# Start-up of the TensorE stream: filler transposes placed around the first layer-0 chunks

A Trainium2 kernel in raw Bass, reviewed for correctness before it was run.

## The reference

~~~python
import numpy as np
import jax
import jax.numpy as jnp
def _softmax(x, axis=-1):
    return jax.nn.softmax(x, axis=axis)
def _gelu(x):
    return jax.nn.gelu(x, approximate=True)
def _silu(x):
    return jax.nn.silu(x)
def _sigmoid(x):
    return jax.nn.sigmoid(x)
def _layernorm(x, axis=-1, eps=1e-05):
    m = jnp.mean(x, axis=axis, keepdims=True)
    v = jnp.var(x, axis=axis, keepdims=True)
    return (x - m) / jnp.sqrt(v + eps)
def _scatter_add(tgt, idx, src, axis=0):
    return tgt.at[idx].add(src)
def _segment_sum(src, seg, n):
    return jax.ops.segment_sum(src, seg, n)
kernel_name = 'mk_rec_standalone_d1_rec_r8_d56f49'
def setup_inputs(seed: int=0):
    np.random.seed(seed)
    _w = jnp.asarray
    def _rec_inputs():
        import jax
        import jax.numpy as jnp
        _rk = jax.random.key(seed)
        r_feature_vals = jax.random.uniform(jax.random.fold_in(_rk, 1), (1024, 39), jnp.float32, 0.0, 0.999994)
        r_feature_ids = jnp.stack([jax.random.randint(jax.random.fold_in(jax.random.fold_in(_rk, 2), 0), (1024,), 331, 999050, jnp.int32), jax.random.randint(jax.random.fold_in(jax.random.fold_in(_rk, 2), 1), (1024,), 18, 999393, jnp.int32), jax.random.randint(jax.random.fold_in(jax.random.fold_in(_rk, 2), 2), (1024,), 148, 999903, jnp.int32), jax.random.randint(jax.random.fold_in(jax.random.fold_in(_rk, 2), 3), (1024,), 200, 999114, jnp.int32), jax.random.randint(jax.random.fold_in(jax.random.fold_in(_rk, 2), 4), (1024,), 1, 999794, jnp.int32), jax.random.randint(jax.random.fold_in(jax.random.fold_in(_rk, 2), 5), (1024,), 1565, 999412, jnp.int32), jax.random.randint(jax.random.fold_in(jax.random.fold_in(_rk, 2), 6), (1024,), 6, 998490, jnp.int32), jax.random.randint(jax.random.fold_in(jax.random.fold_in(_rk, 2), 7), (1024,), 200, 999767, jnp.int32), jax.random.randint(jax.random.fold_in(jax.random.fold_in(_rk, 2), 8), (1024,), 81, 999567, jnp.int32), jax.random.randint(jax.random.fold_in(jax.random.fold_in(_rk, 2), 9), (1024,), 341, 999667, jnp.int32), jax.random.randint(jax.random.fold_in(jax.random.fold_in(_rk, 2), 10), (1024,), 145, 999142, jnp.int32), jax.random.randint(jax.random.fold_in(jax.random.fold_in(_rk, 2), 11), (1024,), 1013, 999756, jnp.int32), jax.random.randint(jax.random.fold_in(jax.random.fold_in(_rk, 2), 12), (1024,), 1554, 999549, jnp.int32), jax.random.randint(jax.random.fold_in(jax.random.fold_in(_rk, 2), 13), (1024,), 725, 999945, jnp.int32), jax.random.randint(jax.random.fold_in(jax.random.fold_in(_rk, 2), 14), (1024,), 3, 997894, jnp.int32), jax.random.randint(jax.random.fold_in(jax.random.fold_in(_rk, 2), 15), (1024,), 62, 999267, jnp.int32), jax.random.randint(jax.random.fold_in(jax.random.fold_in(_rk, 2), 16), (1024,), 71, 999716, jnp.int32), jax.random.randint(jax.random.fold_in(jax.random.fold_in(_rk, 2), 17), (1024,), 441, 999883, jnp.int32), jax.random.randint(jax.random.fold_in(jax.random.fold_in(_rk, 2), 18), (1024,), 1656, 999449, jnp.int32), jax.random.randint(jax.random.fold_in(jax.random.fold_in(_rk, 2), 19), (1024,), 564, 999303, jnp.int32), jax.random.randint(jax.random.fold_in(jax.random.fold_in(_rk, 2), 20), (1024,), 49, 999715, jnp.int32), jax.random.randint(jax.random.fold_in(jax.random.fold_in(_rk, 2), 21), (1024,), 158, 124841, jnp.int32), jax.random.randint(jax.random.fold_in(jax.random.fold_in(_rk, 2), 22), (1024,), 11, 999726, jnp.int32), jax.random.randint(jax.random.fold_in(jax.random.fold_in(_rk, 2), 23), (1024,), 1073, 999500, jnp.int32), jax.random.randint(jax.random.fold_in(jax.random.fold_in(_rk, 2), 24), (1024,), 29, 999811, jnp.int32), jax.random.randint(jax.random.fold_in(jax.random.fold_in(_rk, 2), 25), (1024,), 150, 124982, jnp.int32), jax.random.randint(jax.random.fold_in(jax.random.fold_in(_rk, 2), 26), (1024,), 770, 999483, jnp.int32), jax.random.randint(jax.random.fold_in(jax.random.fold_in(_rk, 2), 27), (1024,), 131, 999906, jnp.int32), jax.random.randint(jax.random.fold_in(jax.random.fold_in(_rk, 2), 28), (1024,), 1371, 998078, jnp.int32), jax.random.randint(jax.random.fold_in(jax.random.fold_in(_rk, 2), 29), (1024,), 433, 998972, jnp.int32), jax.random.randint(jax.random.fold_in(jax.random.fold_in(_rk, 2), 30), (1024,), 39, 124968, jnp.int32), jax.random.randint(jax.random.fold_in(jax.random.fold_in(_rk, 2), 31), (1024,), 275, 999919, jnp.int32), jax.random.randint(jax.random.fold_in(jax.random.fold_in(_rk, 2), 32), (1024,), 137, 999409, jnp.int32), jax.random.randint(jax.random.fold_in(jax.random.fold_in(_rk, 2), 33), (1024,), 171, 999404, jnp.int32), jax.random.randint(jax.random.fold_in(jax.random.fold_in(_rk, 2), 34), (1024,), 363, 999419, jnp.int32), jax.random.randint(jax.random.fold_in(jax.random.fold_in(_rk, 2), 35), (1024,), 136, 999338, jnp.int32), jax.random.randint(jax.random.fold_in(jax.random.fold_in(_rk, 2), 36), (1024,), 276, 999885, jnp.int32), jax.random.randint(jax.random.fold_in(jax.random.fold_in(_rk, 2), 37), (1024,), 444, 999830, jnp.int32), jax.random.randint(jax.random.fold_in(jax.random.fold_in(_rk, 2), 38), (1024,), 42, 999317, jnp.int32)], axis=1)
        return (r_feature_vals, r_feature_ids)
    r_feature_vals, r_feature_ids = _rec_inputs()
    def _L0_rec_setup():
        import jax, jax.numpy as jnp
        import numpy as np
        NUM_FEATURES = 125000
        EMB_DIM = 16
        NUM_FIELDS = 39
        CIN_SIZES = (200, 200, 200)
        DNN_SIZES = (400, 400)
        def _forward(feature_ids, feature_vals, emb, bias_emb, cin_W0, cin_b0, cin_W1, cin_b1, cin_W2, cin_b2, dnn_W0, dnn_b0, dnn_W1, dnn_b1, fc_W, fc_b):
            B = feature_ids.shape[0]
            inputs = emb[feature_ids] * feature_vals[:, :, None]
            input_biases = bias_emb[feature_ids][..., 0] * feature_vals
            Ws = (cin_W0, cin_W1, cin_W2)
            bs = (cin_b0, cin_b1, cin_b2)
            h = inputs
            finals = []
            n_layers = len(CIN_SIZES)
            for i in range(n_layers):
                size = CIN_SIZES[i]
                x = jnp.einsum('bhd,bmd->bhmd', h, inputs)
                x = x.reshape(B, -1, EMB_DIM)
                x = jnp.einsum('bcd,oc->bod', x, Ws[i]) + bs[i][None, :, None]
                x = jax.nn.relu(x)
                if i != n_layers - 1:
                    h, direct = (x[:, :size // 2], x[:, size // 2:])
                else:
                    direct = x
                finals.append(direct)
            cin_result = jnp.sum(jnp.concatenate(finals, axis=1), axis=-1)
            d = inputs.reshape(B, -1)
            d = jax.nn.relu(d @ dnn_W0.T + dnn_b0)
            d = jax.nn.relu(d @ dnn_W1.T + dnn_b1)
            out = (jnp.concatenate((cin_result, d), axis=1) @ fc_W.T + fc_b)[:, 0]
            return out + jnp.sum(input_biases, axis=1)
        key = jax.random.key(seed)
        ks = jax.random.split(key, 16)
        B = 256
        inp = {}
        inp['feature_ids'] = jax.random.randint(ks[0], (B, NUM_FIELDS), 0, NUM_FEATURES)
        inp['feature_vals'] = jax.random.uniform(ks[1], (B, NUM_FIELDS), dtype=jnp.float32)
        inp['emb'] = jax.random.normal(ks[2], (NUM_FEATURES, EMB_DIM), jnp.float32) * 0.02
        inp['bias_emb'] = jax.random.normal(ks[3], (NUM_FEATURES, 1), jnp.float32) * 0.02
        field_nums = [NUM_FIELDS]
        for i, size in enumerate(CIN_SIZES):
            cin_in = field_nums[-1] * NUM_FIELDS
            inp[f'cin_W{i}'] = jax.random.normal(ks[4 + i], (size, cin_in), jnp.float32) / np.sqrt(cin_in)
            inp[f'cin_b{i}'] = jnp.zeros((size,), jnp.float32)
            field_nums.append(size // 2 if i != len(CIN_SIZES) - 1 else size)
        last = NUM_FIELDS * EMB_DIM
        for i, size in enumerate(DNN_SIZES):
            inp[f'dnn_W{i}'] = jax.random.normal(ks[8 + i], (size, last), jnp.float32) / np.sqrt(last)
            inp[f'dnn_b{i}'] = jnp.zeros((size,), jnp.float32)
            last = size
        hidden_size = sum(CIN_SIZES[:-1]) // 2 + CIN_SIZES[-1]
        fc_in = hidden_size + DNN_SIZES[-1]
        inp['fc_W'] = jax.random.normal(ks[12], (1, fc_in), jnp.float32) / np.sqrt(fc_in)
        inp['fc_b'] = jnp.zeros((1,), jnp.float32)
        return inp
    _L0_rec_all = _L0_rec_setup()
    _L0_rec_in = {k: v for k, v in _L0_rec_all.items() if k in ('emb', 'bias_emb', 'cin_W0', 'cin_b0', 'cin_W1', 'cin_b1', 'cin_W2', 'cin_b2', 'dnn_W0', 'dnn_b0', 'dnn_W1', 'dnn_b1', 'fc_W', 'fc_b')}
    del _L0_rec_all
    return {'r_feature_vals': r_feature_vals, 'r_feature_ids': r_feature_ids, 'L0_rec_emb': _L0_rec_in['emb'], 'L0_rec_bias_emb': _L0_rec_in['bias_emb'], 'L0_rec_cin_W0': _L0_rec_in['cin_W0'], 'L0_rec_cin_b0': _L0_rec_in['cin_b0'], 'L0_rec_cin_W1': _L0_rec_in['cin_W1'], 'L0_rec_cin_b1': _L0_rec_in['cin_b1'], 'L0_rec_cin_W2': _L0_rec_in['cin_W2'], 'L0_rec_cin_b2': _L0_rec_in['cin_b2'], 'L0_rec_dnn_W0': _L0_rec_in['dnn_W0'], 'L0_rec_dnn_b0': _L0_rec_in['dnn_b0'], 'L0_rec_dnn_W1': _L0_rec_in['dnn_W1'], 'L0_rec_dnn_b1': _L0_rec_in['dnn_b1'], 'L0_rec_fc_W': _L0_rec_in['fc_W'], 'L0_rec_fc_b': _L0_rec_in['fc_b']}
def reference(r_feature_vals, r_feature_ids, L0_rec_emb, L0_rec_bias_emb, L0_rec_cin_W0, L0_rec_cin_b0, L0_rec_cin_W1, L0_rec_cin_b1, L0_rec_cin_W2, L0_rec_cin_b2, L0_rec_dnn_W0, L0_rec_dnn_b0, L0_rec_dnn_W1, L0_rec_dnn_b1, L0_rec_fc_W, L0_rec_fc_b):
    import jax
    import jax.numpy as jnp
    def _L0_rec_ref(feature_ids, feature_vals, emb, bias_emb, cin_W0, cin_b0, cin_W1, cin_b1, cin_W2, cin_b2, dnn_W0, dnn_b0, dnn_W1, dnn_b1, fc_W, fc_b):
        import jax, jax.numpy as jnp
        import numpy as np
        NUM_FEATURES = 125000
        EMB_DIM = 16
        NUM_FIELDS = 39
        CIN_SIZES = (200, 200, 200)
        DNN_SIZES = (400, 400)
        def _forward(feature_ids, feature_vals, emb, bias_emb, cin_W0, cin_b0, cin_W1, cin_b1, cin_W2, cin_b2, dnn_W0, dnn_b0, dnn_W1, dnn_b1, fc_W, fc_b):
            B = feature_ids.shape[0]
            inputs = emb[feature_ids] * feature_vals[:, :, None]
            input_biases = bias_emb[feature_ids][..., 0] * feature_vals
            Ws = (cin_W0, cin_W1, cin_W2)
            bs = (cin_b0, cin_b1, cin_b2)
            h = inputs
            finals = []
            n_layers = len(CIN_SIZES)
            for i in range(n_layers):
                size = CIN_SIZES[i]
                x = jnp.einsum('bhd,bmd->bhmd', h, inputs)
                x = x.reshape(B, -1, EMB_DIM)
                x = jnp.einsum('bcd,oc->bod', x, Ws[i]) + bs[i][None, :, None]
                x = jax.nn.relu(x)
                if i != n_layers - 1:
                    h, direct = (x[:, :size // 2], x[:, size // 2:])
                else:
                    direct = x
                finals.append(direct)
            cin_result = jnp.sum(jnp.concatenate(finals, axis=1), axis=-1)
            d = inputs.reshape(B, -1)
            d = jax.nn.relu(d @ dnn_W0.T + dnn_b0)
            d = jax.nn.relu(d @ dnn_W1.T + dnn_b1)
            out = (jnp.concatenate((cin_result, d), axis=1) @ fc_W.T + fc_b)[:, 0]
            return out + jnp.sum(input_biases, axis=1)
        return _forward(feature_ids, feature_vals, emb, bias_emb, cin_W0, cin_b0, cin_W1, cin_b1, cin_W2, cin_b2, dnn_W0, dnn_b0, dnn_W1, dnn_b1, fc_W, fc_b)
    y = _L0_rec_ref(r_feature_ids, r_feature_vals, L0_rec_emb, L0_rec_bias_emb, L0_rec_cin_W0, L0_rec_cin_b0, L0_rec_cin_W1, L0_rec_cin_b1, L0_rec_cin_W2, L0_rec_cin_b2, L0_rec_dnn_W0, L0_rec_dnn_b0, L0_rec_dnn_W1, L0_rec_dnn_b1, L0_rec_fc_W, L0_rec_fc_b)
    return y
_drawn_inputs = setup_inputs
def setup_inputs(seed=0):
    import zlib
    import numpy as np
    out = dict(_drawn_inputs(seed))
    spreads = {'L0_rec_cin_b0': (0.0, 0.611),
     'L0_rec_cin_b1': (0.0, 0.8),
     'L0_rec_cin_b2': (0.0, 0.8),
     'L0_rec_dnn_b0': (0.0, 2.0),
     'L0_rec_dnn_b1': (0.0, 2.0)}
    factors = {'r_feature_vals': 3.775,
     'L0_rec_emb': 8.0,
     'L0_rec_bias_emb': 27.976,
     'L0_rec_cin_W0': 8.0,
     'L0_rec_cin_W1': 8.0,
     'L0_rec_cin_W2': 8.0,
     'L0_rec_dnn_W0': 8.0,
     'L0_rec_dnn_W1': 8.0}
    for name, (base, spread) in spreads.items():
        noise = np.random.default_rng([zlib.crc32(name.encode()), seed]).standard_normal(out[name].shape)
        drawn = base * np.exp(spread * noise) if base else spread * noise
        out[name] = jnp.asarray(drawn.astype(out[name].dtype))
    for name, factor in factors.items():
        out[name] = (out[name] * factor).astype(out[name].dtype)
    return out
~~~

## The kernel before

This version passed the check below.

Parts that the change does not touch are left out, as marked.

~~~python
from contextlib import ExitStack
import concourse.bass as bass
from concourse import mybir
P = 128
BATCH = 1024
FIELDS = 39
DIM = 16
VOCAB = 125000
EMB_COLS = DIM + 1
OUTS = 200
HID = 100
DNN = 400
TILES = BATCH // P
CHUNKS = TILES * DIM
SHIFTS = FIELDS // 2 + 1
PAIRS = SHIFTS * FIELDS
K_LAYER = [PAIRS, HID * FIELDS, HID * FIELDS]
KT = [-(-(k + 1) // P) for k in K_LAYER]
COL0 = [2 * OUTS * sum(KT[:n]) for n in range(3)]
QUARTER = 32
H_QUARTER = HID // 4
Q_COLS = QUARTER * KT[1]
GROUP = 4
DENSE_K = [FIELDS * DIM, DNN]
ROWS = [[P] * k for k in KT] + [[min(P, k - t) for t in range(0, k, P)] for k in DENSE_K]
FIRST, SECOND = 3, 4
DKT = len(ROWS[FIRST]) + len(ROWS[SECOND])
EARLY = 4
# ... lines 29 to 31 left out
ALU = mybir.AluOpType
ACT = mybir.ActivationFunctionType
AX_X = mybir.AxisListType.X
H_MAIN = 96
M_MAIN = 31
M_ALL = 60
XT_COLS = 64
ONE = FIELDS
BLOCK_M = 8
LAST_T = KT[1] - 1
SPARE = 24
L0_ROWS = 3 * FIELDS
L0_SLOTS = KT[0] + 1
ORDER = [("P", 0), ("D", 0), ("D", 1), ("P", 1), ("D", 2), ("D", 3), ("P", 2), ("D", 4), ("D", 5), ("P", 3),
         ("D", 6), ("D", 7), ("P", 4), ("D", 8), ("D", 9), ("P", 5), ("D", 10), ("D", 11)]
LAST = CHUNKS - 1
PRING, DRING, BANKS = 3, 4, 3
# ... lines 49 to 77 left out
def rec_kernel(nc, x_store, vals, ids, table, w0_ab, w0_ba, w1, w2, d0, d0_b, d1, d1_b, fc_w, fc_b, out):
    with ExitStack() as ctx:
        def sb(name, shape, dt):
            return ctx.enter_context(nc.sbuf_tensor(name, shape, dt))
        def sem(name):
            return ctx.enter_context(nc.semaphore(name))
        W = sb("W", [P, 2 * OUTS * sum(KT)], F32R)
# ... lines 85 to 97 left out
        fbias = sb("fbias", [P, TILES * FIELDS], F32)
        ident = sb("ident", [P, P], F32)
        fcw = sb("fcw", [P, 2 * OUTS + DNN], F32)
        fcb = sb("fcb", [P, 1], F32)
# ... lines 102 to 117 left out
        NK = len(ROWS[FIRST])
# ... lines 119 to 132 left out
        D_PIECES = [(0, 3, D0_AT), (3, NK, D0_AT + 3 * DNN), (NK, NK + 2, 0), (NK + 2, DKT, 3 * BLOCK_M * P)]
# ... lines 134 to 137 left out
        acc = [ctx.enter_context(nc.psum_tensor(f"acc{n}", [P, 512], F32)) for n in range(3)]
        hrep = [ctx.enter_context(nc.psum_tensor(f"hrep{n + 1}", [P, 4, P], F32)) for n in range(2)]
        prod_d = [ctx.enter_context(nc.psum_tensor(f"prod_d{n}", [P, GROUP * P], F32)) for n in range(BANKS)]
        def dram(name, shape):
            return nc.dram_tensor(name, shape, F32, kind="Internal").ap()
# ... lines 143 to 167 left out
        s_idx = sem("idx_copied")
        s_gather = sem("rows_gathered")
        s_xin = sem("inputs_scaled")
        s_xt = sem("inputs_turned")
# ... lines 172 to 218 left out
        ODD = KT[1] - 3
        BLOCK_SEM = [32, 32, 32, 64]
        PIECES = [[(0, KT[0])]] + 2 * [[(8, 16), (0, 8), (16, 24), (24, ODD), (ODD, KT[1])]]
        W_DONE = [1, 6, 11]
        LIN_DMAS = [2, 8, 8]
        W_DMAS = [7, 13, 13]
# ... lines 225 to 229 left out
        W_NEEDED = [{("P", 0): (s_wlo, 1)},
# ... lines 231 to 401 left out
        def _(pool):
# ... lines 403 to 408 left out
            def gather(m):
                nc.gpsimd.indirect_dma_start(
                    out=raw[:, m * EMB_COLS:(m + 1) * EMB_COLS], out_offset=None, in_=table,
                    in_offset=bass.IndirectOffsetOnAxis(ap=idx[:, m:m + 1], axis=0)).then_inc(s_gather, 16)
            def scale(tile, reuse):
                pool.wait_ge(s_gather, tile * (16 * FIELDS) + 16 * FIELDS)
                waited()
                if reuse:
                    pool.wait_ge(s_xt, tile)
                    waited()
                rows = raw[:].rearrange("p (m d) -> p d m", d=EMB_COLS)
                v = val[:, bass.ds(tile * FIELDS, FIELDS)]
                more = M_ALL - FIELDS
                nc.gpsimd.tensor_tensor(xin[:, :, 0:FIELDS], rows[:, 0:DIM, :],
                                        v.unsqueeze(1).broadcast_to([P, DIM, FIELDS]), ALU.mult).then_inc(s_xin, 1)
                nc.gpsimd.tensor_tensor(xin[:, :, FIELDS:M_ALL], rows[:, 0:DIM, 0:more],
                                        v[:, 0:more].unsqueeze(1).broadcast_to([P, DIM, more]),
                                        ALU.mult).then_inc(s_xin, 1)
                nc.gpsimd.tensor_tensor(fbias[:, bass.ds(tile * FIELDS, FIELDS)], rows[:, DIM, :], v,
                                        ALU.mult).then_inc(s_xin, 1)
                pool.wait_ge(s_xin, 3 * tile + 3)
                waited()
            def product(i, par, k):
                n, layer, tiles = p_num(i, k), layer_of("P", k), tiles_of("P", k)
                if k == 0:
                    if isinstance(i, int) and i < 1:
                        pool.wait_ge(s_l0c, (i + 2) * 2)
                    else:
                        pool.wait_ge(s_l0x, i * 96)
                elif k == 2:
                    pool.wait_ge(s_hrep[0], (i + 1) * 2 - 1)
                    pool.wait_ge(s_xblk[0], (i + 1) * 32)
                elif k == 4:
                    l, count = spread_of(i, 2)
                    pool.wait_ge(s_hrep[l], count * 2 - 1)
                if some(n - 2):
                    pool.wait_ge(s_lo_p, n - 2)
                a, count = tiles[0], len(tiles)
                to = prod_p[:, p_slot(i, k), 0:count * P].rearrange("p (t n) -> p t n", n=P)
                if layer == 0:
                    one, many = l0x[:, 0, :], l0x[:, 1 + a:1 + a + count, :]
                else:
                    one, many = hrep_s[spread_of(i, layer)[0]][:], xrep[:, (par + layer - 1) % 2, a:a + count, :]
                nc.gpsimd.tensor_tensor(to, one.unsqueeze(1).broadcast_to([P, count, P]), many,
                                        ALU.mult).then_inc(s_prod_p, 1)
            def low(i, k):
                n, slot, cols = p_num(i, k), p_slot(i, k), len(tiles_of("P", k)) * P
                pool.wait_ge(s_hi_p, n + 1)
                nc.gpsimd.tensor_tensor(xlo_p[:, slot, 0:cols], prod_p[:, slot, 0:cols],
                                        xhi_p[:, slot, 0:cols].bitcast(F32), ALU.subtract).then_inc(s_lo_p, 1)
            def p_groups(i):
                return [g for kind, g in step_order(i) if kind == "P"]
            def step(i, par, ahead):
                mine = p_groups(i)
                for at, k in enumerate(mine):
                    if at + 1 < len(mine):
                        product(i, par, mine[at + 1])
                    elif ahead is not None:
                        product(i + 1, 1 - par, ahead)
                    low(i, k)
            FREE_AT = 9
            COUNTS = [2] * 5 + [3] * 9 + [2]
            FIRST = [4 * n + 4 for n in range(FREE_AT)] + [FIELDS]
            def gathers(j):
                n = (j - FREE_AT - 1) % DIM
                if j != FREE_AT:
                    for m in range(sum(COUNTS[0:n]), sum(COUNTS[0:n + 1])):
                        gather(m)
            nc.gpsimd.memset(ident[:], 0.0).then_inc(s_ident, 1)
            pool.wait_ge(s_ident, 1)
            nc.gpsimd.affine_select(out=ident[:], in_=ident[:], compare_op=ALU.not_equal, fill=1.0, base=0,
                                    pattern=[[-1, P]], channel_multiplier=1).then_inc(s_ident, 1)
            pool.wait_ge(s_ids, 4)
            for m in range(FIELDS):
                gather(m)
            pool.wait_ge(s_ids, 8)
            pool.wait_ge(s_gather, 16 * FIELDS)
            copy_idx(1, 1)
            product(-1, 1, 0)
            product(-1, 1, 1)
            low(-1, 0)
            low(-1, 1)
            product(0, 0, 0)
            product(0, 0, 1)
            low(0, 0)
            low(0, 1)
            product(0, 0, 2)
            product(0, 0, 3)
            low(0, 2)
            product(1, 1, 0)
            low(0, 3)
            pool.wait_ge(s_xin, 3)
            product(1, 1, 1)
            low(1, 0)
            product(1, 1, 2)
            low(1, 1)
            a, b = PIECES[2][1]
            pool.wait_ge(s_whi, W_DONE[1] + 2)
            nc.gpsimd.tensor_tensor(weights(2)[:, a:b, 1, :], raw_weights(2, a, b),
                                    weights(2)[:, a:b, 0, :].bitcast(F32), ALU.subtract).then_inc(s_wlo2, 1)
            product(1, 1, 3)
            low(1, 2)
            product(1, 1, 4)
            low(1, 3)
            product(1, 1, 5)
            low(1, 4)
            for m in range(FIRST[0]):
                gather(m)
            product(2, 0, 0)
            low(1, 5)
            def tile_step(k, j, rows):
                rows(j)
                if j == FREE_AT:
                    scale(k + 1, True)
                    copy_idx((k + 2) % TILES, k + 2)
                step(k * DIM + (j + 2), j % 2, 0)
            def first_gathers(j):
                if j < FREE_AT:
                    for m in range(FIRST[j], FIRST[j + 1]):
                        gather(m)
                else:
                    gathers(j)
            for j in range(DIM):
                tile_step(0, j, first_gathers)
            with pool.Fori(1, TILES - 1) as k:
                for j in range(DIM):
                    tile_step(k, j, gathers)
            for i in range(2 + DIM * (TILES - 1), CHUNKS):
                step(i, i % 2, p_groups(i + 1)[0])
            step(CHUNKS, 0, None)
            pool.wait_ge(s_lo_p, p_num(CHUNKS, 5) + 1)
            nc.gpsimd.memset(prod_p[:, 0:2, DNN:GROUP * P], 0.0).then_inc(s_dpad, 1)
            def dense_weights_low(n):
                a, b, at = D_PIECES[n]
                pool.wait_ge(s_dwhi, n + 1)
                nc.gpsimd.tensor_tensor(dense_w[:, a:b, 1, :], dense_raw(a, b, at),
                                        dense_w[:, a:b, 0, :].bitcast(F32), ALU.subtract).then_inc(s_dwlo, 1)
            dense_weights_low(0)
            dense_weights_low(1)
            for tile in range(TILES):
                if tile == 2:
                    dense_weights_low(2)
                    dense_weights_low(3)
                pool.wait_ge(s_dxhi, tile + 1)
                s = tile % 3
                nc.gpsimd.tensor_tensor(dx_lo[s], dx[tile], dx_hi[s].bitcast(F32), ALU.subtract).then_inc(s_dxlo, 1)
        @block.tensor
        def _(pe):
            def split_tile(bank, hi, lo, w, first, last):
                pe.matmul(bank[:, 0:2 * OUTS], hi, w, start=first, stop=last, skip_group_check=True)
                return pe.matmul(bank[:, 0:OUTS], lo, w[:, 0:OUTS], start=False, stop=last, skip_group_check=True)
            def multiply(i, kind, g):
                layer, tiles = layer_of(kind, g), tiles_of(kind, g)
                c = i + 1 - layer
                if kind == "P":
                    pe.wait_ge(s_lo_p, p_num(i, g) + 1)
                    slot, hi_ring, lo_ring, done = p_slot(i, g), xhi_p, xlo_p, s_mm_p
                else:
                    pe.wait_ge(s_lo_d, d_num(i, g) + 1)
                    slot, hi_ring, lo_ring, done = d_slot(i, g), xhi_d, xlo_d, s_mm_d
                first, last = (kind, g) in (("P", 0), ("D", 0), ("D", 6)), (kind, g) in (("P", 1), ("P", 3), ("D", 11))
                bank = bank_of(layer, c)
                if first and bank is not acc[layer]:
                    pe.wait_ge(s_hbuf[0], CHUNKS)
                elif first and some(c):
                    pe.wait_ge((s_hbuf[0], s_hbuf[1], s_dot[2])[layer], c)
                if isinstance(i, int) and c == 0 and (kind, g) in W_NEEDED[layer]:
                    pe.wait_ge(*W_NEEDED[layer][(kind, g)])
                for n, t in enumerate(tiles):
                    w = W[:, COL0[layer] + t * 2 * OUTS:COL0[layer] + (t + 1) * 2 * OUTS]
                    hi, lo = hi_ring[:, slot, n * P:(n + 1) * P], lo_ring[:, slot, n * P:(n + 1) * P]
                    start, end = first and n == 0, last and t == tiles[-1]
                    if layer > 0 and t == LAST_T:
                        mm = pe.matmul(bank[:, 0:2 * OUTS], hi, w, start=start, stop=end,
                                       skip_group_check=True)
                    else:
                        mm = split_tile(bank, hi, lo, w, start, end)
                mm.then_inc(done, 1)
            def turn(l, c, i):
                pe.wait_ge(s_hbuf[l], c + 1)
                if not isinstance(c, int) or c > 0:
                    pe.wait_ge(s_prod_d, d_num(i, 5 + 6 * l) + 1)
                pe.transpose(hrep[l][:, 0, :], hbuf[l][:], ident[:]).then_inc(s_turn[l], 1)
            def turn_last():
                pe.wait_ge(s_hbuf[1], CHUNKS)
                pe.wait_ge(s_prod_d, d_num(LAST, 5) + 1)
                pe.transpose(hrep[0][:, 0, :], hbuf[1][:], ident[:]).then_inc(s_turn[0], 1)
            def step(i):
                layers = present(i)
                for kind, g in step_order(i):
                    multiply(i, kind, g)
                    if (kind, g) == ("D", 8) and layers == (1, 2):
                        turn_last()
                    if (kind, g) == ("P", 3) and 2 in layers and 0 in layers:
                        turn(0, i + 1, i)
                    if (kind, g) == ("D", 1) and isinstance(i, int) and i == 1:
                        turn(1, 0, 0)
                    if (kind, g) == ("D", 10) and 1 in layers and 0 in layers:
                        turn(1, i, i)
            def first_inputs(c, banks):
                pe.wait_ge(s_pairs, 2 * c + 2)
                for n in range(L0_SLOTS):
                    t = pe.transpose(banks[n // 4][0:L0_ROWS, n % 4 * P:(n % 4 + 1) * P], pairs(c)[:, n, :], ident[:])
                    if n % 4 == 3:
                        t.then_inc(s_pt, 1)
            pe.wait_ge(s_ident, 2)
            pe.wait_ge(s_pad, 1)
            first_inputs(0, (prod_d[0], prod_d[1]))
            first_inputs(1, (prod_d[2], acc[2]))
            multiply(-1, "P", 0)
            multiply(-1, "P", 1)
            turn(0, 0, -1)
            multiply(0, "P", 0)
            multiply(0, "P", 1)
            multiply(0, "D", 0)
            multiply(0, "D", 1)
            multiply(0, "P", 2)
            multiply(0, "D", 2)
            multiply(0, "D", 3)
            turn(0, 1, 0)
            multiply(0, "D", 4)
            multiply(0, "D", 5)
            multiply(0, "P", 3)
            step(1)
            with pe.Fori(2, LAST - 1) as i:
                step(i)
            step(LAST - 1)
            step(LAST)
            step(CHUNKS)
            def dense_first(tile):
                bank, s = acc[1 + tile % 2], tile % 3
                pe.wait_ge(s_dxlo, tile + 1)
                if tile == 1:
                    pe.wait_ge(s_dot[2], LAST)
                if tile >= 2:
                    pe.wait_ge(s_dh, tile - 1)
                for t, rows in enumerate(ROWS[FIRST]):
                    hi, lo = dx_hi[s][0:rows, t * P:(t + 1) * P], dx_lo[s][0:rows, t * P:(t + 1) * P]
                    whi, wlo = dense_w[0:rows, t, 0, :], dense_w[0:rows, t, 1, :]
                    pe.matmul(bank[:, 0:DNN], hi, whi, start=t == 0, stop=False)
                    pe.matmul(bank[:, 0:DNN], hi, wlo, start=False, stop=False)
                    mm = pe.matmul(bank[:, 0:DNN], lo, whi, start=False, stop=t == NK - 1)
                mm.then_inc(s_da, 1)
            def dense_turn(tile):
                pe.wait_ge(s_dh, tile + 1)
                if tile >= 2:
                    pe.wait_ge(s_dhlo, tile - 1)
                for t in range(4):
                    mm = pe.transpose(prod_d[tile % 2][:, t * P:(t + 1) * P],
                                      dense_h[tile % 2][:, t * P:(t + 1) * P], ident[:])
                mm.then_inc(s_dt, 1)
            def dense_second(tile):
                bank, s = hrep[tile % 2][:].rearrange("p s n -> p (s n)"), tile % 2
                pe.wait_ge(s_dhlo, tile + 1)
                if tile >= 2:
                    pe.wait_ge(s_ddot, tile - 1)
                for t, rows in enumerate(ROWS[SECOND]):
                    hi, lo = dh_hi[s][0:rows, t * P:(t + 1) * P], dh_lo[s][0:rows, t * P:(t + 1) * P]
                    whi, wlo = dense_w[0:rows, NK + t, 0, :], dense_w[0:rows, NK + t, 1, :]
                    pe.matmul(bank[:, 0:DNN], hi, whi, start=t == 0, stop=False)
                    pe.matmul(bank[:, 0:DNN], hi, wlo, start=False, stop=False)
                    mm = pe.matmul(bank[:, 0:DNN], lo, whi, start=False, stop=t == len(ROWS[SECOND]) - 1)
                mm.then_inc(s_db, 1)
            pe.wait_ge(s_dwlo, 2)
            pe.wait_ge(s_dpad, 1)
            for tile in range(TILES):
                dense_first(tile)
                if tile == 2:
                    pe.wait_ge(s_dwlo, 4)
                if tile == TILES - 1:
                    dense_turn(tile - 1)
                if tile >= 2:
                    dense_second(tile - 2)
                if 1 <= tile < TILES - 1:
                    dense_turn(tile - 1)
            dense_turn(TILES - 1)
            dense_second(TILES - 2)
            dense_second(TILES - 1)
        @block.scalar
        def _(act):
            def load_layer0_weights():
                act.wait_ge(s_lin[0], 16 * LIN_DMAS[0])
                act.wait_ge(s_pad, 1)
                for to, src in zip(raw0, (lin_ab, lin_ba)):
                    for j in range(3):
                        n = min(KT[0], SHIFTS - KT[0] * j)
                        act.dma_start(to[FIELDS * j:FIELDS * (j + 1), 0:n, :],
                                      src[KT[0] * FIELDS * j:KT[0] * FIELDS * j + n * FIELDS, :].rearrange(
                                          "(t a) o -> a t o", a=FIELDS)).then_inc(s_w[0], 16)
                act.dma_start(raw0[0][L0_ROWS:L0_ROWS + 1, 0, :], lin_ab[PAIRS:PAIRS + 1, :]).then_inc(s_w[0], 16)
            def split_weights(layer, n):
                a, b = PIECES[layer][n]
                if layer == 0:
                    act.wait_ge(s_wsum, 1)
                else:
                    act.wait_ge(s_w[layer], 16 * W_DMAS[layer])
                nc.scalar.activation(weights(layer)[:, a:b, 0, :], raw_weights(layer, a, b), ACT.Copy).then_inc(s_whi, 1)
            def high(i, kind, g):
                cols = len(tiles_of(kind, g)) * P
                if kind == "P":
                    n, slot = p_num(i, g), p_slot(i, g)
                    act.wait_ge(s_prod_p, n + 1)
                    if some(n - (PRING - 1)):
                        act.wait_ge(s_mm_p, n - (PRING - 1))
                    nc.scalar.activation(xhi_p[:, slot, 0:cols], prod_p[:, slot, 0:cols], ACT.Copy).then_inc(s_hi_p, 1)
                else:
                    n, slot = d_num(i, g), d_slot(i, g)
                    act.wait_ge(s_prod_d, n + 1)
                    if some(n - (DRING - 1)):
                        act.wait_ge(s_mm_d, n - (DRING - 1))
                    nc.scalar.activation(xhi_d[:, slot, 0:cols], prod_d[d_bank(i, g)][:, 0:cols],
                                         ACT.Copy).then_inc(s_hi_d, 1)
            def low_copy(layer, c, i):
                if layer == 2:
                    act.wait_ge(s_mm_d, d_num(i, 11) + 1)
                else:
                    act.wait_ge(s_mm_p, p_num(i, 1 + 2 * layer) + 1)
                if some(c):
                    act.wait_ge(s_acc[layer], c)
                nc.scalar.activation(acc_lo[:, layer, :], bank_of(layer, c)[:, OUTS:2 * OUTS],
                                     ACT.Copy).then_inc(s_acclo[layer], 1)
            def take(l, c):
                act.wait_ge(s_dot[l], c + 1)
                if some(c):
                    act.wait_ge(s_turn[l], c)
                nc.scalar.activation(hbuf[l][:, 0:H_MAIN], acc[l][:, 0:H_MAIN], ACT.Relu)
                nc.scalar.activation(hbuf[l][:, H_MAIN:P].rearrange("p (j i) -> p j i", i=4),
                                     acc[l][:, H_MAIN:HID].unsqueeze(1).broadcast_to([P, 8, 4]),
                                     ACT.Relu).then_inc(s_hbuf[l], 1)
            def spread(l, c, i):
                if l == 1 and isinstance(c, int) and c == LAST:
                    l = 0
                    act.wait_ge(s_turn[0], CHUNKS + 1)
                    act.wait_ge(s_prod_p, p_num(LAST, 3) + 1)
                else:
                    act.wait_ge(s_turn[l], c + 1)
                    if some(c):
                        act.wait_ge(s_prod_p, p_num(i, 3 + 2 * l) + 1)
                h = hrep[l][:, 0, :]
                nc.scalar.activation(hrep_s[l][0:H_MAIN, :], h[0:H_MAIN, :], ACT.Copy)
                nc.scalar.activation(hrep_s[l][H_MAIN:P, :], h[0:QUARTER, :], ACT.Copy).then_inc(s_hrep[l], 1)
                nc.scalar.activation(hrep[l][0:H_MAIN, 2:4, :],
                                     h[0:H_MAIN, :].unsqueeze(1).broadcast_to([H_MAIN, 2, P]), ACT.Copy)
                nc.scalar.activation(hrep[l][H_MAIN:P, 3, :], h[QUARTER:2 * QUARTER, :], ACT.Copy)
                nc.scalar.activation(hrep[l][H_MAIN:P, 2, :], h[2 * QUARTER:3 * QUARTER, :], ACT.Copy)
                nc.scalar.activation(hrep[l][0:P - 4, 1, :], h[0:P - 4, :], ACT.Copy).then_inc(s_hrep[l], 1)
            def p_groups_of(i):
                return [g for kind, g in step_order(i) if kind == "P"]
            def step(i):
                layers = present(i)
                p_groups = p_groups_of(i)
                for kind, g in step_order(i):
                    if kind == "D":
                        high(i, kind, g)
                    elif g != p_groups[-1]:
                        high(i, kind, g + 1)
                    elif 1 in layers and 2 in present(i + 1):
                        high(i + 1, kind, p_groups_of(i + 1)[0])
                    if isinstance(i, int) and i == 1 and kind == "D" and g in W2_AT:
                        split_weights(2, W2_AT[g])
                    if (kind, g) == ("D", 2) and 1 in layers and not (isinstance(i, int) and i < 2):
                        low_copy(2, i - 2, i - 1)
                    if (kind, g) == ("D", 0) and isinstance(i, int) and i == 1:
                        low_copy(1, 0, 0)
                    if (kind, g) == ("D", 1) and isinstance(i, int) and i == 1:
                        take(1, 0)
                    if (kind, g) == ("D", 3) and 1 in layers:
                        spread(1, i - 1, i - 1)
                    if (kind, g) == ("D", 4) and 0 in layers:
                        low_copy(0, i + 1, i)
                    if (kind, g) == ("D", 6) and 0 in layers:
                        take(0, i + 1)
                    if (kind, g) == ("D", 8) and 1 in layers:
                        low_copy(1, i, i)
                    if (kind, g) == ("D", 9) and 0 in layers:
                        spread(0, i + 1, i)
                    if (kind, g) == ("D", 10) and 1 in layers and 0 in layers:
                        take(1, i)
                    if (kind, g) == ("D", 8) and layers == (1, 2):
                        take(1, i)
                    if (kind, g) == ("D", 9) and layers == (1, 2):
                        spread(1, i, i)
                    if (kind, g) == ("D", 6) and layers == (2,):
                        low_copy(2, i - 2, i - 1)
                    if (kind, g) == ("D", 8) and layers == (2,):
                        dense_weights_high(0)
                    if (kind, g) == ("P", 5) and layers == (2,):
                        dense_weights_high(1)
            def dense_weights_high(n):
                a, b, at = D_PIECES[n]
                act.wait_ge(s_draw[n // 2], 32)
                act.wait_ge(s_mm_p, p_num(LAST, 3) + 1)
                nc.scalar.activation(dense_w[:, a:b, 0, :], dense_raw(a, b, at), ACT.Copy).then_inc(s_dwhi, 1)
            def dense_high(tile):
                act.wait_ge(s_dx[tile], 32)
                if tile >= 3:
                    act.wait_ge(s_da, tile - 2)
                nc.scalar.activation(dx_hi[tile % 3], dx[tile], ACT.Copy).then_inc(s_dxhi, 1)
            act.dma_start(lin_ab.rearrange("(t p) o -> p t o", p=P), w0_ab).then_inc(s_lin[0], 16)
            act.dma_start(lin_ba.rearrange("(t p) o -> p t o", p=P), w0_ba).then_inc(s_lin[0], 16)
            load_layer0_weights()
            split_weights(0, 0)
            for n in range(3):
                split_weights(1, n)
            rows_of_weights(act, 2, w2, range(3))
            high(-1, "P", 0)
            high(-1, "P", 1)
            split_weights(1, 3)
            split_weights(1, 4)
            rows_of_weights(act, 2, w2, (3,))
            high(0, "P", 0)
            high(0, "P", 1)
# ... lines 821 to 861 left out
        def _(dve):
# ... lines 863 to 884 left out
            for l in range(2):
                nc.vector.memset(hrep[l][H_MAIN:P, 1, :], 1.0)
            nc.vector.memset(l0x[H_MAIN:P, :, :], 1.0)
            nc.vector.memset(xin[:, :, M_ALL:XT_COLS], 0.0).then_inc(s_pad, 1)
# ... lines 889 to 934 left out
            def product(i, par, d):
# ... lines 936 to 945 left out
                if d % 6 == 5:
                    h = hrep[l][:, 1:1 + count, :]
                else:
                    h = hrep[l][:, 3 - d % 6 // 2 if d % 6 < 4 else 0, :].unsqueeze(1).broadcast_to(
                        [P, count, P])
                nc.vector.tensor_tensor(to, h, xrep[:, (par + layer - 1) % 2, a:a + count, :],
# ... lines 952 to 1001 left out
            dve.wait_ge(s_small, 16)
            dve.wait_ge(s_gather, 16 * FIELDS)
            first_scale(0, EARLY, s_xin0)
            dve.wait_ge(s_xin0, 2)
# ... lines 1006 to 1054 left out
            def dense_dot(tile):
                bank = hrep[tile % 2][:].rearrange("p s n -> p (s n)")[:, 0:DNN]
                dve.wait_ge(s_db, tile + 1)
                nc.vector.tensor_tensor(bank, bank, dense_bias[:, DNN:2 * DNN], ALU.add).then_inc(s_dbsum, 1)
# ... lines 1059 to 1077 left out
            T = TILES
# ... lines 1079 to 1088 left out
def kernel(**inputs):
# ... lines 1090 to 1099 left out
    left = np.tile(field, SHIFTS)
# ... lines 1101 to 1128 left out
    args = [nc.dram_tensor(n, v.shape, mybir.dt.from_np(v.dtype), kind="ExternalInput").ap()
            for n, v in arrays.items()]
    args.append(nc.dram_tensor("scores", (BATCH,), F32, kind="ExternalOutput").ap())
    x_store = nc.dram_tensor("x_store", (BATCH, DIM * FIELDS), F32, kind="Internal").ap()
# ... lines 1133 to 1136 left out
~~~

## The change

The TensorE clock starts at half rate and rises only after some microseconds of sustained work, so the change gives the engine work before its first real inputs arrive. A helper, `turn_nothing`, transposes the identity into a part of `hrep[1]` that holds no live value yet. It runs 110 times once most of the first tile's rows have been gathered, then 40 and 30 times in the two places where the engine would otherwise sit idle. The first products and the recurrent steps should then run at the full clock, with the results unchanged.

~~~diff
--- before.py
+++ after.py
@@ -610,14 +610,21 @@
                 for n in range(L0_SLOTS):
                     t = pe.transpose(banks[n // 4][0:L0_ROWS, n % 4 * P:(n % 4 + 1) * P], pairs(c)[:, n, :], ident[:])
                     if n % 4 == 3:
                         t.then_inc(s_pt, 1)
+            def turn_nothing(times):
+                for _ in range(times):
+                    pe.transpose(hrep[1][:, 0, :], ident[:], ident[:])
             pe.wait_ge(s_ident, 2)
             pe.wait_ge(s_pad, 1)
+            pe.wait_ge(s_gather, 16 * 30)
+            turn_nothing(110)
             first_inputs(0, (prod_d[0], prod_d[1]))
             first_inputs(1, (prod_d[2], acc[2]))
+            turn_nothing(40)
             multiply(-1, "P", 0)
             multiply(-1, "P", 1)
+            turn_nothing(30)
             turn(0, 0, -1)
             multiply(0, "P", 0)
             multiply(0, "P", 1)
             multiply(0, "D", 0)
~~~

## The check

The check is the build for the chip, then a run in the instruction-level simulator with its race detector on. The run must end, and the outputs must be finite and agree with the reference within bounds. The ways it can end:

A. it passes
B. a data race: two accesses to the same memory (SBUF, PSUM or DRAM) that nothing orders, a PSUM bank conflict among them
C. a semaphore race: a wait that different increments can meet, or an increment or clear that is not ordered with a wait and can change what the wait sees
D. deadlock or hang: instructions wait on each other for ever, whether the build finds the cycle, the simulator stops, or the run times out
E. NaN or inf turns up in an output or on the way
F. wrong values: finite, but they differ from the reference by more than the check allows
G. a read of memory that was never written or still holds another tile's data, or an access out of bounds
H. the build refuses the kernel: no space, an operand or instruction that the hardware rules do not allow, or a check of the builder such as low-precision accumulation
I. the chip stops the program with an error

## The review, before the run

**The new wait, `pe.wait_ge(s_gather, 16 * 30)`.** The only producer visible is `gather(m)`, an indirect DMA on the Pool queue with `.then_inc(s_gather, 16)`. Pool runs `for m in range(FIELDS): gather(m)` with no wait between calls, so 39 DMAs are in flight on one semaphore and the total is 624. The new wait asks for 480.

Nothing makes the first 30 DMAs finish before the last nine. Any 30 of the 39 can bring the count to 480, and so can a mixture of partial increments. The Trainium skill's page "DMA: Bandwidth & Descriptors" says that DMAs through one queue are not ordered in completion, and that a shared count below the total does not say which transfer has landed.

Every older wait on this semaphore that is shown takes a full total. Pool and DVE use `16 * FIELDS`, and `scale` uses `tile * (16 * FIELDS) + 16 * FIELDS`. The next tile's gathers are issued only after that wait.

The same habit shows elsewhere. `act.wait_ge(s_w[layer], 16 * W_DMAS[layer])` waits for all 13 DMAs even for one piece, and `s_dx[tile]` gives each tile its own semaphore. The new wait is the only visible one on a DMA semaphore taken in the middle of a batch.

No data depends on the wait, because `turn_nothing` reads only `ident`. A checker that looks only at memory would let it through. One that requires a fixed set of increments behind each wait would refuse it. This line deserves the least trust.

**Deadlock.** The gathers wait for `s_ids` at 4. The PE already needed these rows through `s_pairs`, since DVE waits for all 624 before `first_scale`. The count of 480 is therefore reached before any existing PE work could start, and no new cycle appears.

**`hrep[1]`, slot 0.** The tensor is `[P, 4, P]` fp32, which is 2 KiB, or one bank. DVE writes the same bank with `nc.vector.memset(hrep[l][H_MAIN:P, 1, :], 1.0)`. That precedes the `xin` memset carrying `.then_inc(s_pad, 1)` in the same in-order stream, and the PE waits for `s_pad` before the first filler.

The next users of the bank are `turn(1, 0, 0)` on the PE, in program order, and then `spread(1, ...)` on ACT after `s_turn[1]`. DVE products of layer 2 come later still. No other engine touches the bank while the 180 fillers run.

**Ones in slot 1.** A transpose into slot 0 writes columns 0 to 127 only. By the skill's page "PSUM — Partial Sum Buffer", a start flag clears written-bits and not data, so the 1.0 values survive. The real `turn(1, ...)` already did the same.

**Open accumulation groups.** The 40 fillers precede `multiply(-1, "P", 0)`. The 30 follow `multiply(-1, "P", 1)`, which closes the `acc[0]` group. `hrep[1]` is a separate bank from `acc`, `prod_d` and `hrep[0]`, so no live written-bit is cleared.

**`ident`.** Pool writes it twice and increments `s_ident` twice. The PE waits for 2, and nothing visible writes it again.

**Shapes and dtypes.** Input, identity and output are all 128×128 fp32, the same form as `turn`. The fillers carry no increment, so `s_turn`, `s_pt` and `s_mm_p` keep their counts.

**Numerics.** The filler result is finite and is overwritten by `turn(1, 0, 0)` before anything reads it. Delaying the PE changes no value.

**Speed only.** The skill's page "TensorE: Matmul & The Clock Gate" says transpose mode may not count as activity for the clock gate. The gain is therefore doubtful, but the check does not measure it.

Chances: A 0.32, B 0.04, C 0.58, D 0.02, E 0.005, F 0.01, G 0.01, H 0.01, I 0.005.

Forecast: C

## The result

The version failed with a semaphore race.

~~~text
SemaphoreRace: PE (I-4154) waits for semaphore $125 rows_gathered >= 480, which can be met by Pool (I-1869) (incremented it to 16), Pool (I-1872) (incremented it to 32), Pool (I-1875) (incremented it to 48), Pool (I-1878) (incremented it to 64), Pool (I-1881) (incremented it to 80), Pool (I-1884) (incremented it to 96), Pool (I-1887) (incremented it to 112), Pool (I-1890) (incremented it to 128), Pool (I-1893) (incremented it to 144), Pool (I-1896) (incremented it to 160), Pool (I-1899) (incremented it to 176), Pool (I-1902) (incremented it to 192), Pool (I-1905) (incremented it to 208), Pool (I-1908) (incremented it to 224), Pool (I-1911) (incremented it to 240), Pool (I-1914) (incremented it to 256), Pool (I-1917) (incremented it to 272), Pool (I-1920) (incremented it to 288), Pool (I-1923) (incremented it to 304), Pool (I-1926) (incremented it to 320), Pool (I-1929) (incremented it to 336), Pool (I-1932) (incremented it to 352), Pool (I-1935) (incremented it to 368), Pool (I-1938) (incremented it to 384), Pool (I-1941) (incremented it to 400), Pool (I-1944) (incremented it to 416), Pool (I-1947) (incremented it to 432), Pool (I-1950) (incremented it to 448), Pool (I-1953) (incremented it to 464), Pool (I-1956) (incremented it to 480) and also by Pool (I-1896) (incremented it t [cut]
~~~

## The repair

A later version passed the same check. Against the failing version:

~~~diff
--- before.py
+++ after.py
@@ -610,19 +610,19 @@
                 for n in range(L0_SLOTS):
                     t = pe.transpose(banks[n // 4][0:L0_ROWS, n % 4 * P:(n % 4 + 1) * P], pairs(c)[:, n, :], ident[:])
                     if n % 4 == 3:
                         t.then_inc(s_pt, 1)
             def turn_nothing(times):
                 for _ in range(times):
                     pe.transpose(hrep[1][:, 0, :], ident[:], ident[:])
             pe.wait_ge(s_ident, 2)
             pe.wait_ge(s_pad, 1)
-            pe.wait_ge(s_gather, 16 * 30)
+            pe.wait_ge(s_wlo, W_DONE[0])
             turn_nothing(110)
             first_inputs(0, (prod_d[0], prod_d[1]))
             first_inputs(1, (prod_d[2], acc[2]))
             turn_nothing(40)
             multiply(-1, "P", 0)
             multiply(-1, "P", 1)
             turn_nothing(30)
             turn(0, 0, -1)
             multiply(0, "P", 0)
~~~

## Why

The fault is one line: `pe.wait_ge(s_gather, 16 * 30)`. The visible producer of `s_gather` is `gather(m)`, an indirect DMA on the Pool queue that ends in `.then_inc(s_gather, 16)`. Pool issues the first batch with `for m in range(FIELDS):` and `gather(m)`. No wait stands between the calls, so 39 DMAs can be in flight on one semaphore, for a total of 39 × 16 = 624.

The new wait asks for 480, which is 30 of the 39 increments. Nothing orders the completions of the 39 among themselves. The count can therefore reach 480 through the first 30, or through another 30 while some of the first are still moving data.

The tool's message says this. Its first set runs from `Pool (I-1869) (incremented it to 16)` to `Pool (I-1956) (incremented it to 480)`. The instruction numbers rise by 3, and (1956 − 1869) / 3 + 1 = 30. As the counts start at 16, these are the first 30 gathers of the batch.

The second set begins with `Pool (I-1896)`. It is the tenth in the list, since (1896 − 1869) / 3 = 9. From the tenth gather to the thirty-ninth is again 30. The second set thus looks like the last 30 of the batch, though the message is cut there and this is an inference.

The older waits on this semaphore differ in their value. `pool.wait_ge(s_gather, 16 * FIELDS)` and `dve.wait_ge(s_gather, 16 * FIELDS)` ask for 624, the whole batch. Pool issues the next gathers only after its own wait for 624, so only one set of increments can meet that value. The version before the change passed with those waits in it.

The repair replaces the line with `pe.wait_ge(s_wlo, W_DONE[0])` and changes nothing else. `W_DONE` is `[1, 6, 11]`, so the wait is for `s_wlo` at 1. The PE already used this very wait: `W_NEEDED` begins with `{("P", 0): (s_wlo, 1)`, which `multiply(-1, "P", 0)` reaches with layer 0 and `c` equal to 0. The repair takes that wait earlier in the PE's program.

This removes the cause and does not hide it. The PE no longer waits on a part of an unordered batch. The fillers now start on a different event, by its name the low half of the layer-0 weights, so their start time may move. No run shown measures that.

The three `turn_nothing` calls, their counts and their writes to `hrep[1]` are the same in the failing and the passing version. The passing run therefore clears them for this check.

Waiting for `16 * FIELDS` in the new line should also be unambiguous by the argument above, but it would start the fillers later (not run). Giving the first 30 gathers a semaphore of their own should keep the early start, but the older waits on `s_gather` would then need new values and the other semaphore a wait of its own (not run).

The evidence does not settle which instruction increments `s_wlo`, because those lines are left out. It also does not settle whether the fillers make the kernel faster.

## On a chip

By the code shown, only the checker objects: `turn_nothing` reads `ident`, which `s_ident` guards, and writes a part of `hrep[1]` behind `s_pad`, so a wait met by another set of 30 gathers, or by a mixture of partial increments, changes only when the fillers start. If the code after the wait had read the gathered rows, the harm would be real, since the DMA page cited in the review says that a partial count does not tell which bytes have landed. The failing version has no chip run shown.

## The review in hindsight

The review named the cause and chose its letter. The deciding step was to count the batch against the wait: "so 39 DMAs are in flight on one semaphore and the total is 624. The new wait asks for 480." From there it followed that "Any 30 of the 39 can bring the count to 480", and the message, though cut, reports more than one set that can meet the wait.

Comparing the line with the older waits was the second good step. All of those shown ask for whole batches, and that version had passed.

The review also kept the missing data dependence from deciding the matter. It saw that "`turn_nothing` reads only `ident`" and still held that a checker which "requires a fixed set of increments behind each wait would refuse it".

Its work on `hrep[1]`, the slot-1 ones and the open groups agrees with the passing run, in which the fillers are unchanged.

## What to carry to other kernels

When a wait is added on a semaphore that several DMAs share, count how many increments can be in flight together. Unless something orders those DMAs (being on one queue does not order their completion), wait for the total of the batch, and see that the issue of the next batch is ordered after that total. A wait used only to time some work counts as well: the run above refused one although no data depended on it. If another trigger is wanted, use an event that a single set of increments can produce, as the repair does with `s_wlo`.
